# A change to a kernel

A Trainium2 kernel in Tile. Each change is traced through the code before it is run; then its result is given, and at the end why.

## The reference

~~~python
import numpy as np
import jax
import jax.numpy as jnp
def _softmax(x, axis=-1):
    return jax.nn.softmax(x, axis=axis)
def _gelu(x):
    return jax.nn.gelu(x, approximate=True)
def _silu(x):
    return jax.nn.silu(x)
def _sigmoid(x):
    return jax.nn.sigmoid(x)
def _layernorm(x, axis=-1, eps=1e-05):
    m = jnp.mean(x, axis=axis, keepdims=True)
    v = jnp.var(x, axis=axis, keepdims=True)
    return (x - m) / jnp.sqrt(v + eps)
def _scatter_add(tgt, idx, src, axis=0):
    return tgt.at[idx].add(src)
def _segment_sum(src, seg, n):
    return jax.ops.segment_sum(src, seg, n)
kernel_name = 'mk_pixart_seq_d1_seqx_r4_8f379d'
def setup_inputs(seed: int=0):
    np.random.seed(seed)
    _w = jnp.asarray
    def _rec_inputs():
        import jax
        import jax.numpy as jnp
        _rk = jax.random.key(seed)
        x = -0.0003929 + 0.9999 * jax.random.normal(jax.random.fold_in(_rk, 1), (8, 512, 256), jnp.float32)
        _lenS = 512 - jax.random.randint(jax.random.fold_in(_rk, 7), (8,), 0, max(1, 512 // 4) + 1, jnp.int32)
        _lenS2 = 64 - jax.random.randint(jax.random.fold_in(_rk, 8), (8,), 0, max(1, 64 // 4) + 1, jnp.int32)
        cond_1024 = 0.00782532 + 1.00527 * jax.random.normal(jax.random.fold_in(_rk, 11), (8, 256), jnp.float32)
        _ctx_1024P = jax.random.normal(jax.random.fold_in(_rk, 12), (8, 16, 256), jnp.float32)
        _ctx_1024c = jax.random.dirichlet(jax.random.fold_in(_rk, 512), 0.3 * jnp.ones((16,), jnp.float32), (8, 64))
        _ctx_1024t = jnp.einsum('bsk,bkd->bsd', _ctx_1024c, _ctx_1024P)
        _ctx_1024t = _ctx_1024t * jax.lax.rsqrt(jnp.mean(jnp.square(_ctx_1024t)) + 1e-12) * 0.953939
        ctx_1024 = -0.000761806 + 0.999296 * (_ctx_1024t + 0.3 * jax.random.normal(jax.random.fold_in(_rk, 612), (8, 64, 256), jnp.float32))
        return (x, cond_1024, ctx_1024)
    x, cond_1024, ctx_1024 = _rec_inputs()
    def _L0_xcond_setup():
        import jax, jax.numpy as jnp
        import numpy as np
        H = 256
        RH = 2 * H
        E = 3
        B, T, P = (8, 512, 64)
        LN_EPS = 1e-05
        def _layer_norm(x, gamma, beta):
            mu = jnp.mean(x, axis=-1, keepdims=True)
            var = jnp.mean(jnp.square(x - mu), axis=-1, keepdims=True)
            return (x - mu) * jax.lax.rsqrt(var + LN_EPS) * gamma + beta
        key = jax.random.key(seed)
        ks = jax.random.split(key, 24)
        s = lambda fan_in: 1.0 / np.sqrt(fan_in)
        inp = {'mix_hidden_states': jax.random.normal(ks[0], (B, T, H), jnp.float32), 'global_anchor': jax.random.normal(ks[1], (B, H), jnp.float32), 'prototype_bank': jax.random.normal(ks[2], (B, P, H), jnp.float32), 'ln_gamma': jnp.ones((H,), jnp.float32), 'ln_beta': jnp.zeros((H,), jnp.float32), 'Wq': jax.random.normal(ks[3], (H, H), jnp.float32) * s(H), 'Wk': jax.random.normal(ks[4], (H, H), jnp.float32) * s(H), 'Wv': jax.random.normal(ks[5], (H, H), jnp.float32) * s(H), 'router_W': jax.random.normal(ks[6], (3 * H, E), jnp.float32) * s(3 * H), 'router_b': jnp.zeros((E,), jnp.float32), 'e_w1': jax.random.normal(ks[7], (E, 3 * H, RH), jnp.float32) * s(3 * H), 'e_b1': jnp.zeros((E, RH), jnp.float32), 'e_w2': jax.random.normal(ks[8], (E, RH, H), jnp.float32) * s(RH), 'e_b2': jnp.zeros((E, H), jnp.float32), 'gate_w1': jax.random.normal(ks[9], (3 * H, H), jnp.float32) * s(3 * H), 'gate_b1': jnp.zeros((H,), jnp.float32), 'gate_w2': jax.random.normal(ks[10], (H, H), jnp.float32) * s(H), 'gate_b2': jnp.zeros((H,), jnp.float32), 'out_w': jax.random.normal(ks[11], (H, H), jnp.float32) * s(H), 'out_b': jnp.zeros((H,), jnp.float32)}
        return inp
    _L0_xcond_all = _L0_xcond_setup()
    _L0_xcond_in = {k: v for k, v in _L0_xcond_all.items() if k in ('ln_gamma', 'ln_beta', 'Wq', 'Wk', 'Wv', 'router_W', 'router_b', 'e_w1', 'e_b1', 'e_w2', 'e_b2', 'gate_w1', 'gate_b1', 'gate_w2', 'gate_b2', 'out_w', 'out_b')}
    del _L0_xcond_all
    return {'x': x, 'cond_1024': cond_1024, 'ctx_1024': ctx_1024, 'L0_xcond_ln_gamma': _L0_xcond_in['ln_gamma'], 'L0_xcond_ln_beta': _L0_xcond_in['ln_beta'], 'L0_xcond_Wq': _L0_xcond_in['Wq'], 'L0_xcond_Wk': _L0_xcond_in['Wk'], 'L0_xcond_Wv': _L0_xcond_in['Wv'], 'L0_xcond_router_W': _L0_xcond_in['router_W'], 'L0_xcond_router_b': _L0_xcond_in['router_b'], 'L0_xcond_e_w1': _L0_xcond_in['e_w1'], 'L0_xcond_e_b1': _L0_xcond_in['e_b1'], 'L0_xcond_e_w2': _L0_xcond_in['e_w2'], 'L0_xcond_e_b2': _L0_xcond_in['e_b2'], 'L0_xcond_gate_w1': _L0_xcond_in['gate_w1'], 'L0_xcond_gate_b1': _L0_xcond_in['gate_b1'], 'L0_xcond_gate_w2': _L0_xcond_in['gate_w2'], 'L0_xcond_gate_b2': _L0_xcond_in['gate_b2'], 'L0_xcond_out_w': _L0_xcond_in['out_w'], 'L0_xcond_out_b': _L0_xcond_in['out_b']}
def reference(x, cond_1024, ctx_1024, L0_xcond_ln_gamma, L0_xcond_ln_beta, L0_xcond_Wq, L0_xcond_Wk, L0_xcond_Wv, L0_xcond_router_W, L0_xcond_router_b, L0_xcond_e_w1, L0_xcond_e_b1, L0_xcond_e_w2, L0_xcond_e_b2, L0_xcond_gate_w1, L0_xcond_gate_b1, L0_xcond_gate_w2, L0_xcond_gate_b2, L0_xcond_out_w, L0_xcond_out_b):
    import jax
    import jax.numpy as jnp
    def _L0_xcond_ref(mix_hidden_states, global_anchor, prototype_bank, ln_gamma, ln_beta, Wq, Wk, Wv, router_W, router_b, e_w1, e_b1, e_w2, e_b2, gate_w1, gate_b1, gate_w2, gate_b2, out_w, out_b):
        import jax, jax.numpy as jnp
        import numpy as np
        H = 256
        RH = 2 * H
        E = 3
        B, T, P = (8, 512, 64)
        LN_EPS = 1e-05
        def _layer_norm(x, gamma, beta):
            mu = jnp.mean(x, axis=-1, keepdims=True)
            var = jnp.mean(jnp.square(x - mu), axis=-1, keepdims=True)
            return (x - mu) * jax.lax.rsqrt(var + LN_EPS) * gamma + beta
        x = mix_hidden_states
        nx = _layer_norm(x, ln_gamma, ln_beta)
        q = nx @ Wq
        k = prototype_bank @ Wk
        v = prototype_bank @ Wv
        scores = jnp.einsum('bth,bph->btp', q, k) * H ** (-0.5)
        weights = jax.nn.softmax(scores, axis=-1)
        evidence = jnp.einsum('btp,bph->bth', weights, v)
        anchor = jnp.broadcast_to(global_anchor[:, None, :], nx.shape)
        combined = jnp.concatenate([nx, evidence, anchor], axis=-1)
        router_logits = combined @ router_W + router_b
        router_probs = jax.nn.softmax(router_logits, axis=-1)
        h = jax.nn.silu(jnp.einsum('btc,ecr->bter', combined, e_w1) + e_b1)
        expert_out = jnp.einsum('bter,erh->bteh', h, e_w2) + e_b2
        routed = jnp.sum(expert_out * router_probs[..., None], axis=-2)
        g = jax.nn.sigmoid(jax.nn.silu(combined @ gate_w1 + gate_b1) @ gate_w2 + gate_b2)
        refined_delta = g * (routed @ out_w + out_b)
        return x + refined_delta
    x = _L0_xcond_ref(x, cond_1024, ctx_1024, L0_xcond_ln_gamma, L0_xcond_ln_beta, L0_xcond_Wq, L0_xcond_Wk, L0_xcond_Wv, L0_xcond_router_W, L0_xcond_router_b, L0_xcond_e_w1, L0_xcond_e_b1, L0_xcond_e_w2, L0_xcond_e_b2, L0_xcond_gate_w1, L0_xcond_gate_b1, L0_xcond_gate_w2, L0_xcond_gate_b2, L0_xcond_out_w, L0_xcond_out_b)
    return x
_drawn_inputs = setup_inputs
def setup_inputs(seed=0):
    import zlib
    import numpy as np
    out = dict(_drawn_inputs(seed))
    spreads = {'L0_xcond_ln_gamma': (1.0, 0.2),
     'L0_xcond_ln_beta': (0.0, 0.622),
     'L0_xcond_router_b': (0.0, 0.8),
     'L0_xcond_e_b1': (0.0, 0.41),
     'L0_xcond_e_b2': (0.0, 0.1),
     'L0_xcond_gate_b1': (0.0, 0.8),
     'L0_xcond_gate_b2': (0.0, 0.8),
     'L0_xcond_out_b': (0.0, 0.1)}
    factors = {}
    for name, (base, spread) in spreads.items():
        noise = np.random.default_rng([zlib.crc32(name.encode()), seed]).standard_normal(out[name].shape)
        drawn = base * np.exp(spread * noise) if base else spread * noise
        out[name] = jnp.asarray(drawn.astype(out[name].dtype))
    for name, factor in factors.items():
        out[name] = (out[name] * factor).astype(out[name].dtype)
    return out
~~~

## The kernel

This version passes the check below. Parts that the changes do not touch are left out, as marked.

~~~python
from contextlib import ExitStack
import concourse.bass as bass
import concourse.tile as tile
from concourse import mybir
from concourse.masks import make_identity
from concourse._compat import with_exitstack
F32 = mybir.dt.float32
AF = mybir.ActivationFunctionType
ALU = mybir.AluOpType
AX = mybir.AxisListType
PSUM = bass.MemoryType.PSUM
@with_exitstack
# ... lines 13 to 36 left out
):
    nc = tc.nc
    P = 128
    B, T, H = x.shape
    CT = context.shape[1]
    E, C3, RH = e_w1.shape
    KH = H // P
    NT = T // P
    RC = RH // P
# ... lines 46 to 49 left out
    ED = E - 1
    NP = B // 2
    LN_EPS = 1e-5
    SCALE = float(H) ** -0.5
    const = ctx.enter_context(tc.tile_pool(name="const", bufs=1))
    dram = ctx.enter_context(tc.tile_pool(name="dram", bufs=2, space=bass.MemoryType.DRAM))
    setup = ctx.enter_context(tc.tile_pool(name="setup", bufs=2))
    xpool = ctx.enter_context(tc.tile_pool(name="xpool", bufs=2))
    npool = ctx.enter_context(tc.tile_pool(name="npool", bufs=2))
    work = ctx.enter_context(tc.tile_pool(name="work", bufs=2))
    hpool = ctx.enter_context(tc.tile_pool(name="hpool", bufs=1))
# ... lines 61 to 63 left out
    def bank(i, name):
        ps = psum.tile([P, 512], F32, tag=f"b{i}", name=name)
        bank_of[ps.name] = i
        return ps
    def spares(*banks):
        spare[:] = banks
    def misc(name):
# ... lines 71 to 78 stand in the diff
    behind_t = const.tile([P, 1], F32, tag="behind_t", name="behind_t")
    def gpsimd_behind(column):
        nc.gpsimd.tensor_copy(behind_t, column)
# ... lines 82 to 84 left out
    TB = 32
    NH = T // 2
    NJ = NH // TB
    SIDES = [(i, h) for i in range(2) for h in range(2)]
# ... lines 89 to 92 left out
        lo = h * NH + a * P
# ... lines 94 to 102 left out
    def load_x_blocks(b):
        S["xb", b] = xpool.tile([P, KH, T], F32, tag="xb", name=f"xb_{b}")
        load_blocks([S["xb", b][:, k, :] for k in range(KH)], x[b], 5 if b == B - 2 else 0)
    def rows_of(w):
# ... lines 107 to 126 stand in the diff
    rw, rw2, m0, rw_all, gamma_all = (
        scr[:, NL : NL + 3 * KH * E].rearrange("p (k e) -> p k e", e=E),
        scr[:, NL + P : NL + P + KH * TB].rearrange("p (k e) -> p k e", e=TB),
        scr[:, NL + 2 * P : NL + 2 * P + KH * B],
        scr[:, NL + 4 * P : NL + 4 * P + H * E].rearrange("p (d e) -> p d e", e=E),
# ... lines 132 to 141 left out
    for src, n in (
        (e_b1.rearrange("e (c p) -> (e c) p", p=P), NE),
        (gate_b1.rearrange("(c p) -> c p", p=P), KH),
        (ln_gamma.rearrange("(c p) -> c p", p=P), KH),
        (ln_beta.rearrange("(c p) -> c p", p=P), KH),
        (gate_b2.rearrange("(c p) -> c p", p=P), KH),
# ... lines 148 to 168 left out
    S1, S2, S4 = range(3)
    def load_first(g, part):
        src, n = (e_w1[g], RH) if g < E else (gate_w1, H)
        lo = part * KH
# ... lines 173 to 178 left out
        src = e_w1[g] if g < E else gate_w1
        nc.sync.dma_start(wa[g], rows_of(src[anchor, :]))
    def combine(a, sums, add):
        (a11, a12), (a21, a22) = a
        s1, s2, s4 = sums
# ... lines 184 to 209 left out
    QB = 32
# ... lines 211 to 229 left out
        for _ in range(n):
# ... lines 231 to 272 left out
        ps = bank(1, "ps_kq").rearrange("p (m n) -> p m n", n=H)
# ... lines 274 to 282 left out
        ps = bank(1 - m, f"ps_m_{m}")
# ... lines 284 to 290 left out
        first = m0[:, m * B : (m + 1) * B]
# ... lines 292 to 299 left out
        ps = bank(1, "ps_rb")
# ... lines 301 to 309 left out
        dst = rrow.rearrange("e (i j) -> e j i", i=2)
        src = ps[:ED, :B].rearrange("e (j i) -> e j i", i=2)
        nc.scalar.activation(dst, src, AF.Identity, bias=rb_c[:, 0:1])
# ... lines 313 to 323 left out
    def spread_router_bias():
        for i in range(2):
            nc.gpsimd.dma_start(
                rbias[row_half(i), :, :].rearrange("p j e -> p (j e)"),
                rbd[i].rearrange("j e -> (j e)").partition_broadcast(CT),
            )
# ... lines 330 to 343 stand in the diff
    abias = const.tile([P, NCH, B], F32, tag="abias", name="abias")
    ar = {}
    def turned(ps, rows_of_k, weights, first):
        for k in range(KH):
            w = weights[:, k, :].rearrange("p (c i f) -> p i c f", i=P // QB, f=QB)
            for i in range(P // QB):
                dst = ps[i * QB : (i + 1) * QB, first : first + weights.shape[2] // (P // QB)]
# ... lines 351 to 355 left out
        ps = bank(3, "ps_ar_e")[:, : KH * QB]
# ... lines 357 to 360 left out
        ps = bank(7, "ps_ar")
# ... lines 362 to 364 left out
        blocks = work.tile([P, KH, T], F32, tag="xg", name="ar_blocks", bufs=1)[:, 0, :]
# ... lines 366 to 370 left out
    def anchor_columns(g):
        n = RC if g < E else KH
        cs = slice(g * RC, g * RC + n)
        nc.vector.tensor_tensor(
            abias[:, cs, :],
            ar[g].rearrange("p (c b) -> p c b", b=QB)[:, :, :B],
            b1_c[:, cs].unsqueeze(2).to_broadcast([P, n, B]),
            ALU.add,
# ... lines 379 to 384 stand in the diff
    ow_sb = const.tile([P, KH, H], F32, tag="ow_sb", name="ow_sb")
    gw2_sb = const.tile([P, KH, H], F32, tag="gw2_sb", name="gw2_sb")
    gw2s = const.tile([P, 3, P], F32, tag="gw2s", name="gw2s")
    w2 = {}
    def load_blocks(dst, src, halved=0):
        for k, plane in enumerate(dst):
            for i in range(P // TB):
                lo = k * P + i * TB
                n = NH if k * (P // TB) + i < halved else T
                for t in range(0, T, n):
                    nc.sync.dma_start(
                        plane[i * TB : (i + 1) * TB, t : t + n].rearrange("r (j c) -> r j c", c=TB),
# ... lines 397 to 412 stand in the diff
        if u == 0:
            w2["T"] = [
                work.tile([P, T], F32, tag="r22", name="w2T_0", bufs=1),
                work.tile([P, 2, NJ, TB], F32, tag="w", name="w2T_1", bufs=1).rearrange(
# ... lines 417 to 423 left out
    def second_layer(u):
        e, i = u // 2, 2 * (u % 2)
        ps = bank((4, 6, 7, 3)[u % 4], f"ps_w2o_{u}")
        for d in range(2):
            for k in range(KH):
                c = k * H + d * P
                nc.tensor.matmul(
                    ps[:, d * H : (d + 1) * H], w2["T"][u % 2][:, c : c + P], ow_sb[:, k, :],
                    start=(k == 0), stop=(k == KH - 1),
                )
        c = e * RC + i
# ... lines 435 to 440 stand in the diff
            [[a[:, :, k, i, :] for k in range(2)] for i in range(2)],
            [w2s[:, s, e * RC // 2 : (e + 1) * RC // 2, :] for s in (S1, S2, S4)],
# ... lines 443 to 451 left out
    S = {}
# ... lines 453 to 502 left out
        sums = lg[:, 2, a * NT : (a + 1) * NT]
# ... lines 504 to 524 left out
        xg = work.tile([P, KH, T], F32, tag="xg", name=f"xg_{b}", bufs=1)
# ... lines 526 to 528 left out
        xg = S.pop(("xg", b))
# ... lines 530 to 534 left out
    def combine_x(j, engine, ts=range(4)):
        b11, b21, b12, b22 = (S["nxT", 2 * j + i][:, k, :] for i in range(2) for k in range(KH))
        if 0 in ts:
            S["T", j] = work.tile([P, 3, T], F32, tag="T", name=f"T_{j}", bufs=1)
        t1, t2, t4 = (S["T", j][:, i, :] for i in range(3))
        t3 = b12
        for i, (dst, p, q) in enumerate(((t1, b12, b11), (t2, b22, t1), (t3, b22, b12), (t4, b21, t2))):
# ... lines 542 to 544 left out
        ps = misc(f"ps_s_{j}")
# ... lines 546 to 557 left out
        ps = S.pop(("ps_s", j))
# ... lines 559 to 636 left out
    def spread_probabilities(j):
        n = E * NJ
        prT = work.tile([P, TB], F32, tag="prT", name=f"prT_{j}", bufs=1)
        nc.vector.transpose(prT, pr)
        pd = dram.tile([len(SIDES), E * NH], F32, tag="pd", name=f"pd_{j}")
        for q, (i, h) in enumerate(SIDES):
# ... lines 643 to 654 stand in the diff
        if ("vw", j) not in S and j > JS:
            S["vw", j] = w1[:, KH, :]
        elif ("vw", j) not in S:
            S["vw", j] = work.tile([P, R0 + ED], F32, tag="vw", name=f"vw_{j}", bufs=1)
        n0, n1 = (g * RH, (g + 1) * RH) if g < E else (G0, R0 + ED)
        vw = S["vw", j][:, n0:n1]
        ps = misc(f"ps_vw_{j}_{g}")[:, : n1 - n0]
# ... lines 662 to 676 left out
    JS = NP - 2
# ... lines 678 to 711 left out
        ((b11, b12), (b21, b22)), ts = block_columns(part)
        t1, t2, t4 = (t.rearrange("p k b c -> p k (b c)") if len(t.shape) > 3 else t for t in ts)
        dst, p, m = ((t1, b12, b11), (t2, b22, t1), (b12, b22, b12), (t4, b21, t2))[n]
# ... lines 715 to 717 left out
    def late_product(part, n, ps, start=False):
        ((b11, b12), (b21, b22)), ts = block_columns(part)
        t1, t2, t4 = (t.rearrange("p k b c -> p k (b c)") if len(t.shape) > 3 else t for t in ts)
# ... lines 721 to 724 left out
        first, second = S["vw", JS], w1[:, KH, :]
# ... lines 726 to 755 left out
    U, Z, Y = {}, {}, {}
    last_half, finished = {}, {}
    def product(ps, lhsT, rhs, start=False):
        return nc.tensor.matmul(ps, lhsT, rhs, start=start, stop=True, skip_group_check=not start)
# ... lines 760 to 783 left out
    def silu(j, n, i, d, src=None):
        c = 2 * GROUPS[n] + d
        h = chunk(n, i, d)
        nc.scalar.activation(
            h, h if src is None else src, AF.Silu, bias=abias[:, c, 2 * j + i : 2 * j + i + 1]
        )
    def add(n, i, d, part):
        h = chunk(n, i, d)
# ... lines 792 to 797 stand in the diff
        return nx_operands(j, n, which)[1:]
    def nx_operands(j, n, which):
# ... lines 800 to 802 left out
        def a(k, d):
            return w1[:, k, (c + d) * P : (c + d + 1) * P]
        dst, lhsT, rhs = {
            1: (U, a(0, 0), A[:, 0, :]),
            2: (Y, a(1, 0), A[:, 1, :]),
            3: (Z, ws[:, S4, q, :], Bx[:, 1, :]),
            4: (U, a(1, 1), T_[:, 2, :]),
            5: (Z, ws[:, S1, q, :], T_[:, 0, :]),
# ... lines 811 to 816 left out
    def weigh_chunk(j, m, i, d):
        q = GROUPS[m]
        if d is None:
            b12 = hidden(j, q, 0, 1)
# ... lines 821 to 827 stand in the diff
            for step in steps.get(point, ()):
                step()
        for i in range(2):
            for k in range(KH):
                S["hg", i, k] = hpool.tile([P, T], F32, tag=f"hg{i}{k}", name=f"hg_{2 * j + i}_{k}")
# ... lines 833 to 849 left out
    SLOTS = (
# ... lines 851 to 905 left out
        "P3.6 P4.6 | df.5 s01.5 w00.6",
        "P3.4 P4.4 | s01.6 a10.6",
    )
# ... lines 909 to 915 stand in the diff
        "U.2": 1, "Y.3": 3, "Y.1": 2, "U.3": 0, "Z.3": 4, "U.4": 5, "Y.4": 2, "U.6": 3,
        "Z.6": 6, "U.5": 1, "Z.5": 4, "Z.4": 7, "Y.5": 2, "Y.6": 0,
    }
    ORDER_3 = (
# ... lines 920 to 945 left out
        "P4.6t/0 P4.4b/1 df.6 P4.6t/1 P4.3b/0 U.6/0 w11.6 P4.3b/1 U.6/1 V.4/0 df.3 P4.5t/1 "
        "s01.3 V.4/1 P4.4t/0 w11.4 P4.6b/0 s01.5 P4.4t/1 P4.6b/1 w01.3 "
    )
    LATE_3 = (
# ... lines 950 to 955 stand in the diff
        "I2.2": 1, "I3.1": 3, "Z.5": 0, "Y.1": 2, "U.5": 5, "Y.2": 6, "Z.4": 0, "X.1": 2,
# ... lines 957 to 959 left out
    SLOTS_0 = (
# ... lines 961 to 999 left out
        "U.3 P2.4 | w10.2",
        "P3.4 P5.6 | w11.2 a00.4",
        "P7.6 Z.6 | a10.4 s00.4",
        "P7.4 P2.6 | w01.2 s10.4 w11.3",
# ... lines 1004 to 1010 stand in the diff
        "P4.4 P3.6 | a11.5 s01.3 w11.6",
        "U.6 V.6 | s00.5 w01.3",
        "P4.6 V.5 | s11.5 lg0.3 w00.5",
        "U.5 P3.5 | w11.5",
        "P4.5 P4.6 | lg1.0 lg1.1",
        "P3.5 P4.4 | s01.6 lg1.2 lg1.3",
# ... lines 1017 to 1030 stand in the diff
        "Y.6": 4, "Z.6": 5, "Y.5": 6, "Z.5": 0,
    }
    def half_layers(j):
        slots, late, home = (SLOTS, LATE, HOME) if j else (SLOTS_0, LATE_0, HOME_0)
# ... lines 1035 to 1061 left out
        b0 = 2 * j + 2
# ... lines 1063 to 1092 left out
        def step(token):
# ... lines 1094 to 1127 left out
            elif kind == "s01":
                silu(j, n, 0, 1, U[n])
                read_bank(U[n])
# ... lines 1131 to 1139 stand in the diff
                half(token, k)
            for token in steps.split():
                step(token)
# ... lines 1143 to 1148 left out
    TOP, BOTTOM = row_half(0), row_half(1)
    LOW, HIGH = slice(0, NH), slice(NH, T)
    def inner_tiles():
        first, second = (xpool.tile([P, NT, H], F32, tag="x", name=f"inner_{i}") for i in range(2))
        first, second = (t.rearrange("p t h -> p (t h)") for t in (first, second))
# ... lines 1154 to 1168 left out
        add = nc.vector.tensor_tensor
        for p, step in steps:
# ... lines 1171 to 1195 left out
        x2, x3 = (S["nxT", 2 * j + i][:, 1, :] if ("nxT", 2 * j + i) in S else None for i in range(2))
        c1, c2, c3 = S["in"]
        sub = lambda dst, p, q: nc.vector.tensor_tensor(dst, p, q, ALU.subtract)
        todo = {
            "x1": lambda: nc.scalar.copy(c2[TOP, LOW], x2[BOTTOM, HIGH]),
            "x2": lambda: nc.scalar.copy(c1[BOTTOM, LOW], c1[TOP, HIGH]),
            "x3": lambda: nc.scalar.copy(c1[BOTTOM, HIGH], c2[TOP, HIGH]),
            "x4": lambda: nc.scalar.copy(c3[TOP], x3[BOTTOM, HIGH]),
            "d1": lambda: sub(c1[TOP, LOW], x2[TOP, HIGH], x2[TOP, LOW]),
# ... lines 1205 to 1212 left out
        for step in steps:
# ... lines 1214 to 1218 left out
        def a(v):
            q = 2 * m + v
            return w1[:, 1, 2 * q * P : (2 * q + 1) * P] if p == 2 else ws[:, S4, q, :]
# ... lines 1222 to 1231 left out
    def last_half_layers(j):
# ... lines 1233 to 1245 left out
        banks = {"U.0": U[0], "Z.0": Z[0], "Y.0": Y[0]}
# ... lines 1247 to 1250 left out
        def read(key):
            read_bank(banks[key])
            return banks[key]
# ... lines 1254 to 1288 left out
        def quarters(p, m):
            return S["h", p - 2, m].rearrange("p r (a t) -> p (r a) t", t=NH)
        def step(token):
# ... lines 1292 to 1327 left out
            elif kind[0] == "a":
                role = {"a00": "Y", "a11": "U", "a10": "Z"}[kind]
                add(n, int(kind[1]), int(kind[2]), read(f"{role}.{n}"))
            else:
# ... lines 1332 to 1340 stand in the diff
    gate_sums = {}
    def gate_differences(j, steps=range(4)):
        (b11, b12), (b21, b22) = [[S["hg", i, k] for i in range(2)] for k in range(2)]
        if 0 in steps:
            gate_sums[j] = [
                work.tile([P, T], F32, tag=tag, name=f"g_{name}_{j}", bufs=n)
                for name, tag, n in (("t2", "r21", 1), ("t3", "yb", 2), ("t4", "yb", 2))
            ]
        t2, t3, t4 = gate_sums[j]
        todo = ((b12, b12, b11), (t2, b22, b12), (t3, t2, b11), (t4, b21, t2))
        for n in steps:
            dst, p, m = todo[n]
# ... lines 1353 to 1358 stand in the diff
        hg = [[S["hg", i, k] for i in range(2)] for k in range(2)]
        (b11, b12), (b21, b22) = hg
        gw = [[gw2_sb[:, k, i * P : (i + 1) * P] for k in range(2)] for i in range(2)]
        def scratch_x(tag):
            return work.tile([P, T], F32, tag=tag, name=f"g_{tag}_{j}", bufs=1)
        def gate(k, i, src, part=None):
            if part is not None:
                nc.vector.tensor_tensor(hg[k][i], src, part, ALU.add)
                src = hg[k][i]
            nc.scalar.activation(hg[k][i], src, AF.Sigmoid, bias=gb2_c[:, k : k + 1])
        t2, t3, t4 = gate_sums.pop(j)
        g1, g2, g22 = scratch_x("r11"), scratch_x("r12"), scratch_x("r22")
# ... lines 1371 to 1377 stand in the diff
        run("first")
        spares(6, 7, 4)
        product(y, gw[0][1], b21, start=True)
        product(u, gw2s[:, S2, :], t2)
# ... lines 1382 to 1388 left out
        run("values")
        product(u, gw[1][0], t3)
        gate(1, 1, g22, u)
        run("begin")
# ... lines 1393 to 1399 stand in the diff
            for q in range(NQ):
# ... lines 1401 to 1406 stand in the diff
                d, p, m = (
                    S["h", ii, e].rearrange("p (q k) t -> p q k t", k=2)[:, :, kk, :]
                    for kk, ii in ((k, i), (k2, i2), (k3, i3))
                )
                nc.vector.tensor_tensor(d, p, m, ALU.subtract)
# ... lines 1412 to 1423 stand in the diff
            nc.vector.tensor_tensor(r, r, ps, ALU.add)
        def store(yb, i, row, ts, queues):
            rows_out = out[2 * j + row, ts, :].rearrange("(j r) c -> r j c", r=TB)
            for m in range(P // TB):
                lo = i * P + m * TB
                queues[m % len(queues)].dma_start(
                    rows_out[:, :, lo : lo + TB],
# ... lines 1431 to 1442 stand in the diff
            nc.vector.transpose(yb, xb)
            nc.vector.tensor_tensor(r, r, S["hg", row, i], ALU.mult)
            nc.vector.tensor_tensor(r, r, yb, ALU.add)
        def gated(ps, i, row, ts):
            g = S["hg", row, i][:, ts]
            nc.vector.tensor_tensor(g, ps, g, ALU.mult)
            return g
        def finish_late(r, ps, i, row):
            g = gated(ps, i, row, slice(0, T))
# ... lines 1452 to 1457 stand in the diff
        ug = u
        u, y, z = (bank(i, f"ps_{n}2_{j}") for i, n in ((1, "u"), (3, "y"), (5, "z")))
        experts(u, lambda q: a(q, 0, 0), 0, 0, start=True)
        product(ug, gw[1][1], t4)
        gate(1, 0, ug)
        keep(r11, u)
# ... lines 1464 to 1490 stand in the diff
            rest = work.tile([P, 2, NT, P], F32, tag="xg", name="rest", bufs=1)
            for n, part in enumerate((S["hg", 0, 0], r)):
                pt = misc(f"pt_rest_{n}")
                for t in range(NT):
                    ts = slice(t * P, (t + 1) * P)
# ... lines 1496 to 1512 left out
        rest = turn_rest(r11)
# ... lines 1514 to 1518 left out
        y = work.tile([P, NT, P], F32, tag="yb", name="y_rows")
        for t in range(NT):
            finish_rows(y[:, t, :], rest, tokens[t], t, nc.sync if t % 2 else nc.scalar)
    with tc.manual_schedule(engines=None):
# ... lines 1523 to 1528 left out
        for dst, src in late_rows:
# ... lines 1530 to 1606 left out
        late = []
        for j in range(NP):
            within, between = {}, {}
            def put(where, n, step, *args):
                where.setdefault(n, []).append(lambda: step(*args))
# ... lines 1612 to 1631 left out
            elif j == JS:
                first, second, third, fourth = late_values(1, (6, 5, 7))
                put(within, 1, first)
                put(within, 5, second)
                put(within, 6, lambda third=third: third()())
                put(within, 7, fourth)
# ... lines 1638 to 1645 stand in the diff
                    put(between, "third", inner_weights, ((3, 3), (3, 4)))
                    put(between, "P1", inner_x, j + 1, ("x1",))
                put(between, "begin", transpose_blocks, b0)
# ... lines 1649 to 1673 stand in the diff
                    put(between, "P5", lambda: late[0]())
                put(between, "P7", softmax, j + 1)
                if j + 1 < JS:
# ... lines 1677 to 1686 stand in the diff
_INS = ["x", "cond_1024", "ctx_1024"] + [
    "L0_xcond_" + n
# ... lines 1689 to 1714 left out
~~~

## The check

Each version is built for the chip and then run in the instruction-level simulator with its race detector on. The run must end, and the outputs must be finite and agree with the reference within bounds. A version can fail by a data race, a semaphore race, a deadlock, NaN or inf, wrong values, a read of memory that it has not written, or a refusal by the build. The simulator fills memory that was never written with NaN and refuses most reads of bytes that still belong to an earlier tile. Tile gives a tile its slot at its first write; tiles of one tag take their slots in the order in which the code first writes them, while other ready work may be reordered; a deadlock over slots is found when the kernel is built.

## Change 1, to the kernel above

~~~diff
--- before.py
+++ after.py
@@ -71,8 +71,8 @@
         spare.append(spare.pop(0))
         return bank(spare[-1], name)
     spares(4, 6, 7, 5)
-    def h_tile(i, g, name):
-        return hpool.tile([P, RC, T], F32, tag=f"h{i}{g}", name=name)
+    def h_tile(i, name):
+        return hpool.tile([P, E, RC, T], F32, tag=f"h{i}", name=name)
     ident = const.tile([P, P], F32, tag="ident", name="ident")
     eps_t = const.tile([P, 1], F32, tag="eps_t", name="eps_t")
     warm_t = const.tile([P, 1], F32, tag="warm_t", name="warm_t")
@@ -107,20 +107,21 @@
         return w.rearrange("(k p) n -> p k n", p=P)
     NX = B * CT // P
     HK = KH * RH
-    def scratch(i, g, name):
-        return h_tile(i, g, name).rearrange("p r t -> p (r t)")
+    scr_tiles = [h_tile(i, f"scr_{i}") for i in range(2)]
+    def scratch(i, g):
+        return scr_tiles[i][:, g].rearrange("p r t -> p (r t)")
     def by_k(flat, n):
         return flat.rearrange("p (k n) -> p k n", n=n)
-    scr = scratch(1, 2, "scr_ctx")
+    scr = scratch(1, 2)
     ctx_sb, ctxT = by_k(scr[:, :HK], H), by_k(scr[:, HK:], B * CT)
-    scr = scratch(1, 1, "scr_w")
+    scr = scratch(1, 1)
     wk_sb, wq_sb, wqT, wv_sb = (by_k(scr[:, i * KH * H : (i + 1) * KH * H], H) for i in range(4))
-    scr = scratch(0, 2, "scr_k")
+    scr = scratch(0, 2)
     wkT, wkqT = (by_k(scr[:, i * KH * H : (i + 1) * KH * H], H) for i in range(2))
     rrow = scr[:ED, HK : HK + B]
-    scr = scratch(0, 0, "scr_wa0")
+    scr = scratch(0, 0)
     wa = {0: by_k(scr[:, :HK], RH), E: by_k(scr[:, HK : HK + KH * H], H)}
-    scr = scratch(1, 0, "scr_small")
+    scr = scratch(1, 0)
     rows = scr[:, P : 2 * P]
     zeros = nc.const_aps.tensor(0.0, [P, P])
     NL = 2 * P + H
@@ -330,14 +331,14 @@
     def store_router_rows(j):
         S["vrd", j] = dram.tile([2, ED, CT], F32, tag="vrd", name=f"vrd_{j}")
         for i in range(2):
-            nc.gpsimd.dma_start(
+            (nc.sync if j else nc.gpsimd).dma_start(
                 S["vrd", j][i].rearrange("e c -> c e"), S["vw", j][row_half(i), R0:]
             )
     def spread_router_rows(j):
         vrd = S.pop(("vrd", j))
         S["vr", j] = work.tile([P, ED, 2, TB], F32, tag="vr", name=f"vr_{j}", bufs=1)
         for i in range(2):
-            nc.gpsimd.dma_start(
+            (nc.sync if j else nc.gpsimd).dma_start(
                 S["vr", j][row_half(i), :, :, :].rearrange("p e g c -> p (e g c)"),
                 vrd[i].rearrange("e c -> (e c)").partition_broadcast(CT),
             )
@@ -379,6 +380,8 @@
         )
     w2o = const.tile([P, NE, H], F32, tag="w2o", name="w2o")
     w2s = const.tile([P, 3, NE // 2, P], F32, tag="w2s", name="w2s")
+    HC = P // 2
+    wsub = const.tile([P, 2, 3, E, HC], F32, tag="wsub", name="wsub")
     b2o = const.tile([P, KH, E], F32, tag="b2o", name="b2o")
     b2T = const.tile([P, KH, QB], F32, tag="b2T", name="b2T")
     nc.gpsimd.memset(b2T, 0.0)
@@ -397,16 +400,15 @@
                         src[t : t + n, lo : lo + TB].rearrange("(j r) c -> r j c", r=TB),
                     )
     def late_scratch():
-        scr = scratch(1, 1, "scr_wa")
+        scr = scratch(1, 1)
         wa[1], wa[2] = by_k(scr[:, :HK], RH), by_k(scr[:, HK:], RH)
     def load_second(e):
         if e + 1 < E:
             block = xpool.tile([P, KH, RH], F32, tag="xb", name=f"w2_{e}")
             w2[e] = [block[:, k, :] for k in range(KH)]
         else:
-            w2[e] = [
-                work.tile([P, RH], F32, tag=tag, name=f"w2_{e}_{tag}", bufs=1) for tag in ("r11", "r12")
-            ]
+            block = wsub.rearrange("p a s e c -> p (a s e c)")
+            w2[e] = [block[:, k * RH : (k + 1) * RH] for k in range(KH)]
         load_blocks(w2[e], e_w2[e])
     def transpose_second(u):
         e, i = u // 2, 2 * (u % 2)
@@ -435,6 +437,68 @@
         nc.scalar.copy(w2o[:, c : c + 2, :].rearrange("p c n -> p (c n)"), ps)
         if i:
             combine_second(e)
+        if u == 2 * E - 1:
+            for p in SPLIT:
+                combine_sub(p)
+    SPLIT = (2, 4)
+    def combine_sub(p):
+        (a11, a12), (a21, a22) = sub_weights(p)
+        s1, s2, s4 = sub_sums(p)
+        add = nc.gpsimd.tensor_tensor
+        add(s1, a21, a22, ALU.add)
+        add(s2, s1, a11, ALU.subtract)
+        add(a21, a21, a11, ALU.subtract)
+        add(s4, s2, a12, ALU.subtract)
+        for a in (s2, a11):
+            nc.gpsimd.tensor_scalar_mul(a, a, -1.0)
+    def restore_sub(p):
+        (a11, _), (a21, _) = sub_weights(p)
+        nc.gpsimd.tensor_scalar_mul(a11, a11, -1.0)
+        nc.gpsimd.tensor_tensor(a21, a21, a11, ALU.add)
+    def sub_weights(p):
+        lo = P if p == 4 else 0
+        w = w2o[:, 1::2, lo : lo + P].rearrange("p (e v) c -> p v e c", v=2)
+        return [[w[:, v, :, i * HC : (i + 1) * HC] for v in range(2)] for i in sub_rows(p)]
+    def sub_rows(p):
+        return (1, 0) if p == 4 else (0, 1)
+    def sub_sums(p):
+        return [wsub[:, SPLIT.index(p), s] for s in (S1, S2, S4)]
+    def sub_blocks(j, p):
+        i, k = (1, 0) if p == 4 else (0, 1)
+        return [
+            [S["h", i][:, :, 2 * v + k, t * NH : (t + 1) * NH] for t in range(2)] for v in range(2)
+        ]
+    def sub_temps(j):
+        def pieces(flat):
+            return [by_e(flat[:, n * E * NH : (n + 1) * E * NH]) for n in range(2)]
+        if j == JS:
+            tail = pieces(S["vw", j])
+        else:
+            tail = [
+                by_e(xpool.tile([P, NT, H], F32, tag="x", name=f"sub_{j}_{n}").rearrange("p t h -> p (t h)")[:, : E * NH])
+                for n in range(2)
+            ]
+        held = work.tile([P, 2 * ED * T], F32, tag="pb", name=f"sub_{j}", bufs=1)
+        S["sub", j] = {2: pieces(held), 4: tail}
+    def by_e(flat):
+        return flat.rearrange("p (e t) -> p e t", t=NH)
+    def sub_step(j, p, n):
+        (b11, b12), (b21, b22) = sub_blocks(j, p)
+        t1, t2 = S["sub", j][p]
+        dst, src = {0: (t1, b12), 1: (t1, b11), 5: (t2, b22), 2: (t2, t1), 3: (b12, b22), 4: (b21, t2)}[n]
+        if n in (0, 5):
+            nc.sync.dma_start(dst, src)
+        else:
+            nc.gpsimd.dma_start(dst, src, accum_op=ALU.add)
+    def sub_operands(j, p, n):
+        (a11, a12), (a21, a22) = sub_weights(p)
+        s1, s2, s4 = sub_sums(p)
+        (b11, b12), (b21, b22) = sub_blocks(j, p)
+        t1, t2 = S["sub", j][p]
+        return {
+            1: (a11, b11), 2: (a12, b21), 3: (s4, b22), 4: (a22, b21),
+            5: (s1, t1), 6: (s2, t2), 7: (a21, b12),
+        }[n]
     def combine_second(e):
         a = w2o[:, e * RC : (e + 1) * RC, :].rearrange("p (q k) (i c) -> p q k i c", k=2, i=2)
         combine(
@@ -643,12 +707,19 @@
             nc.gpsimd.dma_start(
                 pd[q].rearrange("(n c) -> n c", c=TB), prT[q * TB : q * TB + n, :]
             )
-        S["pb", j] = work.tile([P, 2, 2, E, NH], F32, tag="pb", name=f"pb_{j}", bufs=1)
+        first = [work.tile([P, T], F32, tag=f"r1{i + 1}", name=f"pb0_{j}_{i}", bufs=1) for i in range(2)]
+        rest = work.tile([P, 2, 2, ED, NH], F32, tag="pb", name=f"pb_{j}", bufs=1)
+        for i in range(2):
+            nc.gpsimd.dma_start(by_side(first[i]), pd[2 * i : 2 * i + 2, :NH].partition_broadcast(P))
         for i in range(2):
             nc.gpsimd.dma_start(
-                S["pb", j][:, i].rearrange("p h e t -> p h (e t)"),
-                pd[2 * i : 2 * i + 2].partition_broadcast(P),
-            )
+                rest[:, i].rearrange("p h e t -> p h (e t)"),
+                pd[2 * i : 2 * i + 2, NH:].partition_broadcast(P),
+            )
+        S["pb", j] = first, rest
+    def probabilities(j, i, e):
+        first, rest = S["pb", j]
+        return rest[:, i, :, e - 1, :] if e else by_side(first[i])
     def by_side(flat):
         return flat.rearrange("p (h t) -> p h t", h=2)
     def value_weights(j, g, copy=nc.scalar.copy, whole=True):
@@ -792,6 +863,11 @@
         nc.vector.tensor_tensor(h, h, part, ALU.add)
     def keep_part(n, i, d, part):
         nc.scalar.copy(chunk(n, i, d), part)
+    def hidden_tiles(j):
+        for i in range(2):
+            S["h", i] = h_tile(i, f"h_{2 * j + i}")
+            for e in range(E):
+                S["h", i, e] = S["h", i][:, e]
     def hidden(j, q, k, i):
         return S["h", i, 2 * q // RC][:, (2 * q + k) % RC, :]
     def nx_factors(j, n, which):
@@ -821,7 +897,15 @@
             nc.vector.tensor_tensor(b12, b12, hidden(j, q, 0, 0), ALU.subtract)
         else:
             h = by_side(hidden(j, q, d, i))
-            nc.vector.tensor_tensor(h, h, S["pb", j][:, i, :, 2 * q // RC, :], ALU.mult)
+            p = probabilities(j, i, 2 * q // RC)
+            if j == NP - 1 or not d or i:
+                nc.vector.tensor_tensor(h, h, p, ALU.mult)
+                return
+            for t in range(2):
+                if t == q % 2:
+                    nc.vector.scalar_tensor_tensor(h[:, t, :], h[:, t, :], -1.0, p[:, t, :], ALU.mult, ALU.mult)
+                else:
+                    nc.vector.tensor_tensor(h[:, t, :], h[:, t, :], p[:, t, :], ALU.mult)
     def gate_layer(j, steps):
         n = 0
         def run(point):
@@ -909,7 +993,8 @@
     LATE = (
         "s01.4 a10.4",
         "s10.6 s10.4",
-        "w01.5 w01.6 w01.4 w10.6 w10.4 df.6 df.4",
+        "w01.5 w01.6 w01.4 df.6 df.4",
+        "w10.6 w10.4",
     )
     HOME = {
         "U.0": 0, "Z.0": 2, "Y.0": 3, "W.0": 1, "Y.2": 4, "Z.2": 5, "U.1": 6, "Z.1": 7,
@@ -950,6 +1035,7 @@
         "",
         "s10.4 s01.4 s01.6",
         "w01.5 w10.4 w01.4 w01.6 df.4",
+        "",
     )
     HOME_3 = {
         "Z.1": 7, "U.1": 4, "Z.3": 5, "I2.0": 6, "I3.0": 1, "U.2": 7, "W.0": 3, "Z.2": 6,
@@ -1004,7 +1090,7 @@
         "P7.5 P7.6 | a00.6",
         "P2.5 P7.4 | w10.3 t0 s00.6",
         "Y.5 Z.5 | w00.4 a11.4",
-        "P5.6 P5.5 | w10.4 s11.4",
+        "P5.6 P5.5 | s11.4",
         "P4.3 P7.5 | w00.6 k11.6 w11.4",
         "P5.5 P2.5 | a11.6 t1",
         "U.4 P4.3 | k11.5 a00.5 s11.6",
@@ -1017,14 +1103,14 @@
         "P3.6 P4.5 | s01.4 a10.5",
     )
     UNITS_0 = (
-        "s10.5 w01.6 a10.6 s01.5 s10.6",
-        "w01.4",
-        "t2 w10.5",
+        "s10.5 w01.6 a10.6 s01.5",
+        "t2 s10.6 w01.4",
+        "",
         "t3 xb0 xb1 w01.5",
         "t4",
-        "t5 w10.6",
+        "t5",
     )
-    LATE_0 = ("", "", "df.1 df.2 df.3 df.4 df.5 df.6")
+    LATE_0 = ("df.1 df.2 df.3 df.4 df.5 df.6", "", "", "w10.4 w10.5 w10.6")
     HOME_0 = {
         "U.0": 0, "Z.0": 2, "Y.0": 3, "W.0": 1, "U.2": 4, "Z.1": 5, "U.1": 6, "Y.1": 7, "Z.2": 1,
         "Y.2": 2, "U.6": 3, "U.3": 7, "Y.3": 0, "U.5": 2, "Z.3": 5, "U.4": 1, "Z.4": 0, "Y.4": 6,
@@ -1131,9 +1217,7 @@
             else:
                 silu(j, n, i, d)
         opened = set()
-        for e in range(E):
-            for i in range(2):
-                S["h", i, e] = h_tile(i, e, f"h_{2 * j + i}_{e}")
+        hidden_tiles(j)
         for slot in slots:
             products, steps = slot.split("|")
             for k, token in enumerate(products.split()):
@@ -1332,9 +1416,7 @@
                 i, d = int(kind[1]), int(kind[2])
                 src = {"s01": "U"}.get(kind) if not n else {"s00": "Y", "s10": "X", "s01": "U"}.get(kind)
                 silu(j, n, i, d, None if src is None else read(f"{src}.{n}"))
-        for e in range(E):
-            for i in range(2):
-                S["h", i, e] = h_tile(i, e, f"h_{2 * j + i}_{e}")
+        hidden_tiles(j)
         for token in ORDER_3.split():
             step(token)
         S["late", j] = [lambda t=tokens: [step(x) for x in t.split()] for tokens in LATE_3]
@@ -1353,6 +1435,9 @@
             nc.vector.tensor_tensor(dst, p, m, ALU.subtract)
     def outputs(j, steps):
         last = j == NP - 1
+        if last:
+            for p in SPLIT:
+                restore_sub(p)
         def run(point):
             for step in steps.get(point, ()):
                 step()
@@ -1371,7 +1456,7 @@
         u, z, y = (bank(i, f"ps_g{n}_{j}") for n, i in (("u", 0), ("z", 2), ("y", 4)))
         product(u, gw[0][0], b11, start=True)
         product(z, gw2s[:, S1, :], b12, start=True)
-        finish, finish_silu, weigh_last = S.pop(("late", j))
+        finish, finish_silu, weigh_last, weigh_more = S.pop(("late", j))
         finish()
         nc.scalar.copy(g1, u)
         nc.scalar.copy(g22, z)
@@ -1393,7 +1478,6 @@
         weigh_last()
         run("gate")
         NQ = NE // 2
-        pb = S["pb", j]
         def a(q, i, k):
             return w2o[:, 2 * q + k, i * P : (i + 1) * P]
         def experts(ps, lhs, k, i, start=False):
@@ -1401,6 +1485,16 @@
                 product(ps, lhs(q), hidden(j, q, k, i), start=start and q == 0)
         def combo(s):
             return lambda q: w2s[:, s, q, :]
+        def fourth_differences():
+            def quarters(k, i, e, at):
+                return S["h", i, e].rearrange("p c (h t) -> p (c h) t", h=2)[:, at, :]
+            for e in range(E):
+                for lo, step, op in ((1, 3, ALU.subtract), (0, 5, ALU.add)):
+                    d, b21 = (
+                        quarters(k, i, e, slice(lo + 2 * k, lo + 2 * k + step + 1, step))
+                        for k, i in ((0, 1), (1, 0))
+                    )
+                    nc.vector.tensor_tensor(d, b21, d, op)
         def subtract(dst, other):
             (k, i), (k2, i2), (k3, i3) = dst, *other
             for e in range(E):
@@ -1412,12 +1506,12 @@
         def bias_sum(role, i, row):
             r = work.tile([P, T], F32, tag=role, name=f"{role}_{j}", bufs=1)
             nc.scalar.activation(
-                by_side(r), pb[:, row, :, 1, :], AF.Identity, bias=b2o[:, i, 0:1],
+                by_side(r), probabilities(j, row, 1), AF.Identity, bias=b2o[:, i, 0:1],
                 scale=b2o[:, i, 1:2],
             )
             for e in range(2, E):
                 nc.vector.scalar_tensor_tensor(
-                    by_side(r), pb[:, row, :, e, :], b2o[:, i, e : e + 1], by_side(r), ALU.mult, ALU.add
+                    by_side(r), probabilities(j, row, e), b2o[:, i, e : e + 1], by_side(r), ALU.mult, ALU.add
                 )
             return r
         def keep(r, ps):
@@ -1431,12 +1525,20 @@
                     yb[m * TB : (m + 1) * TB, ts].rearrange("r (j c) -> r j c", c=TB),
                 )
         def finish(r, ps, i, row):
+            nc.vector.tensor_tensor(r, r, ps, ALU.add)
+            finish_sum(r, i, row)()
+        def weigh_sum(r, i, row):
+            nc.vector.tensor_tensor(r, r, S["hg", row, i], ALU.mult)
+        def finish_sum(r, i, row):
+            weigh_sum(r, i, row)
+            return turn_sum(r, i, row)
+        def turn_sum(r, i, row):
             yb = work.tile([P, T], F32, tag="yb", name=f"yb_{2 * j + row}_{i}")
-            nc.vector.tensor_tensor(r, r, ps, ALU.add)
-            nc.vector.tensor_tensor(r, r, S["hg", row, i], ALU.mult)
             nc.vector.transpose(yb, r)
-            nc.gpsimd.tensor_tensor(yb, yb, S["xb", 2 * j + row][:, i, :], ALU.add)
-            store(yb, i, row, slice(0, T), (nc.sync,))
+            def send():
+                nc.gpsimd.dma_start(yb, S["xb", 2 * j + row][:, i, :], accum_op=ALU.add)
+                store(yb, i, row, slice(0, T), (nc.sync,))
+            return send
         def finish_early(r, i, row):
             xb = S["xb", 2 * j + row][:, i, :]
             yb = work.tile([P, T], F32, tag="yb", name=f"yb_{2 * j + row}_{i}")
@@ -1452,6 +1554,49 @@
             nc.vector.tensor_tensor(r, r, g, ALU.add)
             nc.vector.transpose(g, r)
             store(g, i, row, slice(0, T), (nc.scalar, nc.sync))
+        def split_products(sums, send):
+            chain, banks = (
+                {p: bank(b, f"ps_{name}{p}_{j}") for p, b in zip(SPLIT, bs)}
+                for name, bs in (("chain", (0, 2)), ("split", (5, 4)))
+            )
+            tile_ = work.tile([P, KH, T], F32, tag="xg", name=f"sub_g_{j}", bufs=1)
+            rest = {p: tile_[:, n, :] for n, p in enumerate(SPLIT)}
+            near, far = ({p: (TOP, BOTTOM)[sub_rows(p)[n]] for p in SPLIT} for n in range(2))
+            def home(p, n):
+                if n in (1, 6, 7):
+                    return chain[p][far[p], LOW]
+                return banks[p][far[p] if n == 4 else near[p], HIGH if n in (3, 5) else LOW]
+            def both(n):
+                todo = [(home(p, n), *sub_operands(j, p, n)) for p in SPLIT]
+                for e in range(E):
+                    for ps, lhs, rhs in todo:
+                        product(ps, lhs[:, e, :], rhs[:, e, :], start=n in (1, 2, 4, 5) and e == 0)
+            def read(n, dst, rows, ts):
+                for p in SPLIT:
+                    src, to = home(p, n), dst[p][rows[p], ts]
+                    if ts == slice(0, T):
+                        src, to = src.unsqueeze(1).to_broadcast([HC, 2, NH]), by_side(to)
+                    nc.scalar.copy(to, src)
+            both(1)
+            read(1, rest, near, LOW)
+            both(2)
+            for p in (4, 2):
+                sub_step(j, p, 4)
+            send()
+            run("split")
+            both(6)
+            read(6, rest, near, HIGH)
+            both(5)
+            read(5, banks, far, HIGH)
+            both(7)
+            read(7, rest, far, slice(0, T))
+            both(3)
+            for p in SPLIT:
+                nc.vector.tensor_tensor(sums[p], sums[p], rest[p], ALU.add)
+            run("last")
+            both(4)
+            for p in SPLIT:
+                keep(sums[p], banks[p])
         r11, r22, r12, r21 = (
             bias_sum(f"r{i + 1}{row + 1}", i, row) for i, row in ((0, 0), (1, 1), (0, 1), (1, 0))
         )
@@ -1464,27 +1609,46 @@
         run("P1")
         experts(z, combo(S1), 0, 1, start=True)
         subtract((0, 1), ((1, 1), (0, 1)))
+        weigh_more()
+        if not last:
+            sub_temps(j)
+            for n in (0, 5, 1, 2):
+                sub_step(j, 2, n)
         keep(r22, z)
         run("P8")
         subtract((0, 0), ((0, 1), (0, 0)))
         run("P5")
         experts(u, combo(S2), 0, 1)
         keep(r12, u)
-        gpsimd_behind(r12[:, 0:1])
+        if not last:
+            fourth_differences()
+            if j == JS:
+                (b11, b12), _ = sub_blocks(j, 4)
+                nc.vector.tensor_tensor(S["sub", j][4][0], b12, b11, ALU.add)
+            for n in (5,) if j == JS else (0, 5, 1):
+                sub_step(j, 4, n)
+            run("t1")
+            sub_step(j, 4, 2)
+            for p in SPLIT:
+                sub_step(j, p, 3)
+            run("t2")
+        else:
+            gpsimd_behind(r12[:, 0:1])
         run("P6")
-        if j + 1 < NP:
-            experts(y, lambda q: a(q, 0, 1), 1, 0, start=True)
-            finish(r11, y, 0, 0)
-            run("P2")
-            subtract((0, 1), ((1, 0), (0, 1)))
-            experts(u, lambda q: a(q, 1, 0), 0, 0)
-            finish(r22, u, 1, 1)
-            run("P7")
+        if not last:
             experts(z, combo(S4), 1, 1)
             finish(r12, z, 0, 1)
             run("P3")
-            experts(u, lambda q: a(q, 1, 1), 0, 1)
-            finish(r21, u, 1, 0)
+            experts(u, lambda q: a(q, 1, 0), 0, 0)
+            keep(r21, u)
+            keep(r22, u)
+            send = finish_sum(r22, 1, 1)
+            run("P7")
+            split_products({2: r11, 4: r21}, send)
+            finish_sum(r11, 0, 0)()
+            weigh_sum(r21, 1, 0)
+            run("turn")
+            turn_sum(r21, 1, 0)()
             run("P4")
             return
         def turn_rest(r):
@@ -1638,8 +1802,8 @@
             if j + 1 < NP:
                 b0, b1 = 2 * j + 2, 2 * j + 3
                 if j + 2 < NP:
-                    put(between, "begin", load_x, b0 + 2)
-                    put(between, "begin", load_x, b1 + 2)
+                    put(between, "split", load_x, b0 + 2)
+                    put(between, "last", load_x, b1 + 2)
                 else:
                     put(between, "first", inner_weights, ((3, 1), (2, 1), (2, 2), (2, 4)))
                     put(between, "second", inner_weights, ((3, 2), (2, 3)))
@@ -1649,25 +1813,31 @@
                 put(between, "gate", regroup_x, b1)
                 put(between, "values", value_weights, j + 1, E)
                 put(between, "begin", store_router_rows, j + 1)
-                put(between, "begin", spread_router_rows, j + 1)
+                put(between, "P1", spread_router_rows, j + 1)
                 put(between, "P8", transpose_blocks, b1)
                 if j == JS:
                     put(between, "P8", inner_x, j + 1, ("x4",))
-                    put(between, "P5", inner_x, j + 1, ("d1", "d2", "d3", "d4", "x2", "x3"))
+                    put(between, "P3", inner_x, j + 1, ("d1", "d2", "d3", "d4", "x2", "x3"))
                 if j + 1 == JS:
                     put(between, "P6", lambda: late[1]())
                 put(between, "P6", scores, j + 1)
                 if j + 1 == JS:
                     put(between, "P6", lambda: late.append(late[2]()))
+                if j + 1 < JS:
+                    put(between, "P6", value_weights, j + 1, 2, nc.scalar.copy, False)
+                    put(between, "P3", value_differences, j + 1, 2)
                 put(between, "P6", exponents, j + 1)
                 if j + 1 == JS:
                     put(between, "P6", lambda: late.pop()())
+                    put(between, "P3", lambda: late[3]())
                     for n in range(4):
-                        put(between, "P6", late_difference, 1, n)
-                put(between, "P6", combine_x, j + 1, nc.gpsimd)
-                if j + 1 < JS:
-                    put(between, "P6", value_weights, j + 1, 2)
-                elif j + 1 == JS:
+                        put(between, "P3", late_difference, 1, n)
+                for point, ts in (
+                    (("t2", (0, 1)), ("split", (2, 3))) if j == JS
+                    else (("t1", (0,)), ("t2", (1,)), ("P3", (2,)), ("split", (3,)))
+                ):
+                    put(between, point, combine_x, j + 1, nc.gpsimd, ts)
+                if j + 1 == JS:
                     def late_start():
                         late[:] = late_values(0, (0, 2, 4))
                     put(between, "P1", late_start)
@@ -1677,10 +1847,8 @@
                     put(between, "P7", value_weights, j + 1, 0)
                 put(between, "P7", evidence_logits, j + 1)
                 put(between, "P7", router_logits, j + 1)
-                if j + 1 == JS:
-                    put(between, "P7", lambda: late[3]())
-                put(between, "P3", turn_weights, j + 1)
-                put(between, "P3", router_exp, j + 1)
+                put(between, "turn", turn_weights, j + 1)
+                put(between, "turn", router_exp, j + 1)
             gate_layer(j, within)
             (half_layers if j + 1 < NP else last_half_layers)(j)
             outputs(j, between)
~~~

### Trace

1. Hunks, in diff order.
- `h_tile`: one `[P, E, RC, T]` tile per `i`, tags `h0`, `h1`, replacing six tags.
- `scratch` now slices `scr_tiles`; `late_scratch` reuses the slice (1,1).
- Router row DMAs use `nc.sync` when `j` is nonzero.
- New const `wsub`; `w2[2]` is staged there.
- New `combine_sub`, `restore_sub`, `sub_*` helpers, over odd chunks of `w2o` and tags `pb`, `x`, `vw`.
- `spread_probabilities`: expert 0 goes to tags `r11`, `r12`; the rest to `pb`.
- `weigh_chunk`: negates some half chunks of `d=1, i=0`.
- `LATE`, `LATE_3`, `SLOTS_0`, `UNITS_0`, `LATE_0`: `w` and `df` tokens move; a fourth late list appears.
- `outputs`: `weigh_more`, `fourth_differences`, `split_products` on banks 0, 2, 5, 4; products 2 and 4 are split for `not last`.
- The main schedule moves points.

2. Sizes. `h` per `i` is 3·4·512·4 = 24 KiB, equal to three old tiles. `wsub` has 2·3·3·64 = 1152 floats; `block[:, k*RH:(k+1)*RH]` reaches 1024, so it fits. `pb` has 2·2·2·256 = 2048 floats; `held` is `2*ED*T` = 2048, and its two pieces use 1536. `pd[..., :NH]` and `[NH:]` split 768 into 256 and 512, matching the tiles.

3. Does `combine_sub` destroy staged `w2[2]` too early? It runs at `u == 5`, after unit 5's products have consumed the turned weights, and both users name `wsub`, so Tile orders them. `w2o[:, 1::2, lo:lo+P]` gives 6 chunks, viewed as 3 experts by 2 `v`. The GpSimd operands are all SBUF. For the last pair `restore_sub` negates `a11` back and adds it to `a21`: (A21−A11)+A11. That undoes the stored forms.

4. Sub-product signs. Stored: a11 = −A11, a21 = A21−A11, s1 = S1, s2 = −S2, s4 = S2−A12. In `weigh_chunk`, `t == q % 2` negates b11 (v=0, t=0) and b22 (v=1, t=1).
- The steps give t1 = B12−B11, t2 = −B22+T1 = −T2, b12 = B12−B22, b21 = B21−T2.
- Products 1, 3, 6 and 7 have two flipped factors and come out positive; product 4 comes out as −A22·T4.
- The output blocks M1+M2, M1+M6+M5+M3, M1+M6+M7−M4 and M1+M6+M7+M5 are what the rule needs.

5. `fourth_differences`: with `k=1`, `lo=1, step=3` gives quarters 3 and 6 (the plain ones, `subtract`); `lo=0, step=5` gives 2 and 7 (the negated ones, `add`). With `k=0` they are 1, 4 and 0, 5. So the block for p = 4 carries the same sign pattern. For `j == JS` t1 is `b12 + b11` with b11 negated, the same T1.

6. PSUM. Does `start` of product 5, at near/HIGH, damage M2 at near/LOW? By the Trainium skill's PSUM page the first-matmul flag clears written bits over the bank's written quadrants, not data, and M2 receives no later matmul. Product 3 then accumulates at near/HIGH, whose bits product 5 set. Product 4 starts in the far quadrants at LOW; M5, put at far/HIGH by ScalarE, keeps its data. Tile orders the engines sharing a bank.

7. Tags. `g1` takes `r11` after the expert-0 probabilities. Does a late weigh still need those? The late `w` tokens carry groups 4, 5, 6. `GROUPS` is left out, so which experts they are is not shown. `sub_temps` takes `pb` after `weigh_more()` and after all `bias_sum` reads, so that release has its reads behind it.

8. Token meaning. `silu(j, n, 0, 1, U[n])` serves `s01`, and `add(n, int(kind[1]), int(kind[2]), …)` shows the digits as `i`, `d`. The dispatch of `w` in `half_layers` is left out. Could its digits be reversed, so that `w10` weighs `i=0, d=1`? `SLOTS_0` has `w10.3 t0 s00.6` well before `s01.3`. Were `w10.3` the chunk (0,1), `s01.3` would later overwrite the weighed chunk from `U[3]`, and the version before could not pass. `ORDER_3` likewise has `df.3` before `s01.3` and `w01.3`. So `w10` weighs `i=1, d=0`, which is `hidden(j, q, 0, 1)`.

9. `df` is the branch `d is None`: `b12 = hidden(j, q, 0, 1)`, then `tensor_tensor(b12, b12, hidden(j, q, 0, 0), ALU.subtract)`. It needs both operands weighed, so `w10.n` must precede `df.n`. Before: `SLOTS_0` had `w10.4`, `UNITS_0` had `w10.5` and `w10.6`, and `LATE_0` put `df` last. `LATE` read `w10.6 w10.4 df.6 df.4`.

10. After, first pair: `LATE_0 = ("df.1 df.2 df.3 df.4 df.5 df.6", "", "", "w10.4 w10.5 w10.6")`. `finish()` runs the first list; `weigh_more()` runs the last. For group 1 nothing printed moved. For group 4, `df.4` subtracts the weighed h(0,0) from an h(0,1) that has its silu but no probability. Groups 5 and 6 go the same way.

11. Could `weigh_more` still repair this? In `outputs` the order is `experts(z, combo(S1), 0, 1, start=True)`, then `subtract((0, 1), ((1, 1), (0, 1)))`, then `weigh_more()`. Product 5 has consumed the wrong T1 already, and the chunk then holds T2. Multiplying T2 by batch 1's probability weighs all its terms, h(1,1) and h(0,0) included, a second time. Nothing printed divides or rebuilds it. At that point only h(1,0), token `w01`, could still be weighed harmlessly.

12. The middle pairs repeat it for groups 4 and 6: `df.6 df.4` in the third list, `w10.6 w10.4` in the fourth. The last pair uses `LATE_3`, where `w10.4` still precedes `df.4`.

13. Main schedule: `load_x` moves to `split` and `last`, after `send()` has read `xb` for (1,1); `turn_sum` of the other rows also reads `S["xb", …]`, but tag `xb` has two slots. For pair 0, `split` loads b0+2 (batch 4) and `last` loads b1+2. Batch 0's `xb` is still read by `finish_sum(r11, 0, 0)` after `split_products`. Whether `load_x` writes tag `xb` at all is left out, so no deadlock can be claimed.

14. Weighing. The order fault of steps 9 to 11 holds on every schedule, since Tile keeps the written dependencies; all values stay finite and written, and no access is unordered. The wrong T1 and T2 feed most output blocks of the first three pairs. The slot questions of steps 7 and 13 rest on unseen lines. The forecast is a completed run with finite, wrong outputs; the main doubt is the unprinted `w` dispatch.

Verdict before the run: it gives wrong values (chance of passing: 20 in 100).

### Result

The version gave wrong values.

~~~text
output 0 (8, 512, 256): relative error 1.422e-01 (under 2e-2 is asked for); farthest at (5, 494, 131): -3.6429622173309326 for -1.878391981124878
~~~

## Trying a fix

Steps 9 to 12 found it: `df` precedes `w10` in `LATE_0` and `LATE`. The message's farthest element, batch 5, is row 1 of pair 2, whose sums take the damaged products 5 and 6. Repair: weigh `w10` before `df`; in `LATE`, defer the harmless `w01` instead.

~~~diff
--- before.py
+++ after.py
@@ -994,6 +994,6 @@
         "s01.4 a10.4",
         "s10.6 s10.4",
-        "w01.5 w01.6 w01.4 df.6 df.4",
-        "w10.6 w10.4",
+        "w10.6 w10.4 df.6 df.4",
+        "w01.5 w01.6 w01.4",
     )
     HOME = {
@@ -1111,5 +1111,5 @@
         "t5",
     )
-    LATE_0 = ("df.1 df.2 df.3 df.4 df.5 df.6", "", "", "w10.4 w10.5 w10.6")
+    LATE_0 = ("", "", "w10.4 w10.5 w10.6 df.1 df.2 df.3 df.4 df.5 df.6", "")
     HOME_0 = {
         "U.0": 0, "Z.0": 2, "Y.0": 3, "W.0": 1, "U.2": 4, "Z.1": 5, "U.1": 6, "Y.1": 7, "Z.2": 1,
~~~

Both operands of each `df` are now weighed once, before product 5. The deferred `w01` chunks are first read after `weigh_more()`, by the sub-block steps, and carry their sign flips by then. No tile or list count changes. Signs of the split products recount correctly. The remaining doubts are the left-out dispatch and a second value fault behind this one; a pass is likely. Chance of passing: 82 in 100.

The patched version passed the check.

The run confirms that weighing `w10` before `df` cures the fault in the simulator; the patched version was not run on a chip. No run tested either hunk alone. In `LATE` the deferral survives, with `w01` in the last list. In `LATE_0` that list is now empty, so the first pair defers no weighing to `weigh_more()`; its `w10.4` to `w10.6` are deferred only as far as the third list. Its differences return from the first list to the third: that part of the change is given up. `LATE_3` already had the right order.

## Why change 1 failed

The rule is the code's own arithmetic: a difference of weighed chunks needs both terms weighed first, because the two probabilities differ and no later scaling of the difference can supply them. Before the change the order of the tokens alone protected these lines, with `w10` ahead of `df`. Tile keeps the written order of these conflicting accesses, so a chip would compute the same wrong sums.

The trace in hindsight. The forecast was right. Steps 8 to 11 decided it, with two slips of wording.

Step 10, "For group 1 nothing printed moved": `df.1` moved from the third list of `LATE_0` to the first; only its weighing stayed.

Step 11, "weighs all its terms … a second time": T2 is h(1,1) − h(0,1) + h(0,0). Two of the three are weighed again, while h(0,1) gets its first weighing.

Step 8 inferred the left-out `w` dispatch from other token strings; the passing run agrees with it. The doubts of steps 7 and 13, the `r11` reuse and the `xb` slots, lie in lines that the patched version keeps, and it passed in the simulator.

To carry over. When step tokens are moved between lists to defer work, check for each in-place scaling, whether it or its reader moved, that no subtraction or product that needs the scaled chunk now runs ahead of it. Of two similar tokens, check by its indices which one may be deferred.
